# A change to a kernel

A Trainium2 kernel in raw Bass for eight cores. Each change is traced through the code before it is run; then its result is given, and at the end why.

## The inputs

From the reference program:

~~~python
kernel_name = 'mk_hybrid_d1_jaxref_1024_caf3f5'
~~~

The reference program's inputs, by name, type and shape, before any split over the cores:

~~~text
L0_attn_a_x: float32 [8, 4096, 1024]
L0_attn_a_proj_q: float32 [8, 1024, 128]
L0_attn_a_proj_k: float32 [1024, 128]
L0_attn_a_proj_v: float32 [1024, 128]
L0_attn_a_proj_o: float32 [8, 1024, 128]
L0_attn_b_Wk: float32 [1024, 1024]
L0_attn_b_bk: float32 [1024]
L0_attn_b_Wv: float32 [1024, 1024]
L0_attn_b_bv: float32 [1024]
L0_attn_b_ln_g: float32 [1024]
L0_attn_b_ln_b: float32 [1024]
L0_attn_b_Wo: float32 [1024, 1024]
L0_attn_b_bo: float32 [1024]
L0_ffn_w_gate: int32 [3072, 1024]
L0_ffn_w_up: int32 [3072, 1024]
L0_ffn_w_down: int32 [1024, 3072]
~~~

## The kernel

This version passes the check below. Parts that the changes do not touch are left out, as marked.

~~~python
import numpy as np
from contextlib import ExitStack
import concourse.bass as bass
import concourse.mybir as mybir
from concourse.bass_utils import run_bass_kernel_spmd
F32 = mybir.dt.float32
BF16 = mybir.dt.bfloat16
I32 = mybir.dt.int32
AF = mybir.ActivationFunctionType
ALU = mybir.AluOpType
AX = mybir.AxisListType
S, D, HID, NH, DK = 4096, 1024, 3072, 8, 128
NT = S // 128
NQ = 8
EPS = 1e-5
S127 = float(np.float32(1.0 / 127.0))
QUAT_BOUND = [
    (0, [(1, 0, 0), (-1, 1, 1), (-1, 2, 2), (-1, 3, 3)]),
    (1, [(1, 0, 1), (1, 1, 0), (1, 2, 3), (-1, 3, 2)]),
    (2, [(1, 0, 2), (-1, 1, 3), (1, 2, 0), (1, 3, 1)]),
    (3, [(1, 0, 3), (1, 1, 2), (-1, 2, 1), (1, 3, 0)]),
]
QUAT_RETR = [
# ... lines 24 to 27 left out
]
QORDER = [(0, 0, 0), (0, 1, 0), (1, 0, 0), (1, 1, 0), (0, 1, 1), (1, 1, 1), (0, 2, 0), (1, 2, 0),
          (0, 2, 1), (1, 2, 1), (0, 3, 0), (1, 3, 0), (0, 3, 1), (1, 3, 1)]
SLOTS = 19
QHEADS = {6: (0,), 8: (1,), 10: (2,), 12: (3,), 14: (4, 5), 16: (6, 7)}
NB0 = 10
HM = 7
class Slots:
    def __init__(self, sems):
        self.sems, self.n, self.at = sems, [0] * len(sems), {}
    def count(self, key, i):
        self.n[i] += 16
        self.at[key] = (self.sems[i], self.n[i])
        return self.sems[i]
    def wait(self, E, key):
        E.wait_ge(*self.at[key])
def build():
    nc = bass.Bass("TRN2", target_bir_lowering=False, dynamic_dma_scratch_size=16384)
    dx0 = nc.dram_tensor("x0", [S, D], F32, kind="ExternalInput")
    dpq = nc.dram_tensor("pq", [128, NH * 1024], F32, kind="ExternalInput")
    dpk = nc.dram_tensor("pk", [128, 1024], F32, kind="ExternalInput")
    dpv = nc.dram_tensor("pv", [128, 1024], F32, kind="ExternalInput")
    dpo = nc.dram_tensor("po", [128, NH * 1024], F32, kind="ExternalInput")
    dWk = nc.dram_tensor("Wk", [128, 8 * D], F32, kind="ExternalInput")
    dbk = nc.dram_tensor("bk", [1, D], F32, kind="ExternalInput")
    dWv = nc.dram_tensor("Wv", [128, 8 * D], F32, kind="ExternalInput")
    dbv = nc.dram_tensor("bv", [1, D], F32, kind="ExternalInput")
    dlng = nc.dram_tensor("lng", [128, 8], F32, kind="ExternalInput")
    dlnb = nc.dram_tensor("lnb", [128, 8], F32, kind="ExternalInput")
    dWo = nc.dram_tensor("Wo", [128, 8 * D], F32, kind="ExternalInput")
    dbo = nc.dram_tensor("bo", [1, D], F32, kind="ExternalInput")
    dwgu = nc.dram_tensor("wgu", [128, 48 * 1024], I32, kind="ExternalInput")
    dwd = nc.dram_tensor("wd", [128, 24 * 1024], I32, kind="ExternalInput")
    dy = nc.dram_tensor("y", [S, D], F32, kind="ExternalOutput")
    dx1 = nc.dram_tensor("x1s", [S, D], F32)
    dx2 = nc.dram_tensor("x2s", [S, D], F32)
    dx3 = nc.dram_tensor("x3s", [S, D], F32)
    dwgu16 = nc.dram_tensor("wgu16", [128, 48 * 1024], BF16)
    dwd16 = nc.dram_tensor("wd16", [128, 24 * 1024], BF16)
    with ExitStack() as g:
        T = lambda *a: g.enter_context(nc.sbuf_tensor(*a))
        sem = lambda name: g.enter_context(nc.semaphore(name))
# ... lines 70 to 74 left out
        cast = Slots([sem("w_cast0"), sem("w_cast1")])
        NCAST = 18
        def stage_a():
            with ExitStack() as aw:
                TA = lambda *a: aw.enter_context(nc.sbuf_tensor(*a))
# ... lines 80 to 85 left out
                poT = TA("poT", [128, NH * 1024], BF16)
                Q_all = [TA(f"Q_all{i}", [128, NH * 512], BF16) for i in range(2)]
                O_st = [TA(f"O_st{i}", [128, NH * 512], BF16) for i in range(2)]
                NPT = 8
                PT = [TA(f"PT{i}", [128, 1024], BF16) for i in range(NPT)]
                NXB = 6
                xb = [TA(f"xa{i}", [128, D], F32) for i in range(NXB)]
                xn = [TA(f"xna{i}", [128, D], BF16) for i in range(3)]
                bns = [TA(f"bnsa{i}", [128, 12], F32) for i in range(2)]
                mv = TA("mva", [128, 2 * NT], F32)
                rstd = TA("rstda", [128, NT], F32)
                nmr = TA("nmra", [128, NT], F32)
                sq = TA("sq", [128, 512], BF16)
                tot = TA("tot", [32, 512], F32)
                rec = TA("rec", [32, 512], F32)
                ones2d = TA("ones2d", [128, 128], BF16)
# ... lines 102 to 108 left out
                PA = lambda n, w: aw.enter_context(nc.psum_tensor(n, [128, w], F32))
# ... lines 110 to 113 left out
                const_ok = sem("a_const")
                pos_ok = sem("a_pos")
                pkv_ok = sem("a_pkv")
                pq_ok = sem("a_pq")
                po_ok = sem("a_po")
                xl = Slots([sem(f"a_xl{i}") for i in range(NXB)])
                xs = Slots([sem(f"a_xs{i}") for i in range(NXB)])
# ... lines 121 to 146 left out
                qk_ok = sem("a_qk")
                exp_ok = sem("a_exp")
                pv_ok = sem("a_pv")
                s_ok = sem("a_s")
                add_ok = sem("a_add")
                rec_ok = sem("a_rec")
                o_ok = sem("a_o")
                y_ok = sem("a_y")
                res_ok = sem("a_res")
                CONSTS = 7
                def xt_out(t):
                    return bass.AP(xT, t * 128, [[8 * S, 128], [S, 8], [1, 128]])
                def sync(E):
                    def xload(t):
                        if t >= NXB:
                            E.wait_ge(ap_ok, t - NXB + 1)
                        E.dma_start(xb[t % NXB][:, :], dx0[t * 128:(t + 1) * 128, :]).then_inc(
                            xl.count(("n", t), t % NXB), 16)
                    for t in range(NXB - 1):
# ... lines 166 to 168 left out
                    for b in range(NQ):
                        for tt in range(4):
                            t = 4 * b + tt
                            if t < NXB:
                                E.wait_ge(ap_ok, NT)
                            else:
                                xs.wait(E, t - NXB)
                            E.dma_start(xb[t % NXB][:, :], dx0[t * 128:(t + 1) * 128, :]).then_inc(
                                xl.count(("r", t), t % NXB), 16)
                        for tt in range(4):
                            t = 4 * b + tt
                            E.wait_ge(res_ok, 2 * t + 2)
                            E.dma_start(dx1[t * 128:(t + 1) * 128, :], xb[t % NXB][:, :]).then_inc(
                                xs.count(t, t % NXB), 16)
                    for t in range(NT - NXB, NT):
                        xs.wait(E, t)
                def gpsimd(E):
                    E.memset(ceps[:, :], EPS).then_inc(const_ok, 1)
                    E.dma_start(pk_sb[:, :], dpk[:, :]).then_inc(pkv_ok, 16)
                    E.dma_start(pv_sb[:, :], dpv[:, :]).then_inc(pkv_ok, 16)
                    E.memset(ones2d[:, :], 1.0).then_inc(const_ok, 1)
                    E.dma_start(pq_sb[:, :], dpq[:, :]).then_inc(pq_ok, 16)
                    E.memset(ones_col[:, :], 1.0).then_inc(const_ok, 1)
                    E.memset(triu[:, :], 0.0).then_inc(const_ok, 1)
                    E.memset(ident[:, :], 1.0).then_inc(const_ok, 1)
                    E.wait_ge(const_ok, 5)
                    E.affine_select(out=ident[:, :], in_=ident[:, :], compare_op=ALU.is_equal, fill=0.0,
                                    base=0, pattern=[[-1, 128]], channel_multiplier=1).then_inc(const_ok, 1)
                    E.affine_select(out=triu[:, :], in_=triu[:, :], compare_op=ALU.is_gt, fill=1.0,
                                    base=0, pattern=[[-1, 128]], channel_multiplier=1).then_inc(const_ok, 1)
                    E.iota(posi[:, :], pattern=[[128, NT]], base=1, channel_multiplier=1).then_inc(pos_ok, 1)
                    def ksquare(b, heads):
                        E.wait_ge(k_ok, b + 1)
                        if b:
                            E.wait_ge(kn_ps, b)
                        if heads:
                            E.wait_ge(qn_ps, heads)
                        E.tensor_tensor(sq[:, :], K_fm[:, b * 512:(b + 1) * 512],
                                        K_fm[:, b * 512:(b + 1) * 512], ALU.mult).then_inc(ksq_ok, 1)
                    def qsquare(n, blocks=NQ):
                        b, h = n // NH, n % NH
                        E.wait_ge(q_ok, n + 1)
                        if n:
                            E.wait_ge(qn_ps, n)
                        E.wait_ge(kn_ps, blocks)
                        src = Q_all[b % 2][:, h * 512:(h + 1) * 512]
                        E.tensor_tensor(sq[:, :], src, src, ALU.mult).then_inc(qsq_ok, 1)
                    heads = 0
                    for u in range(3, SLOTS, 2):
                        for h in QHEADS.get(u - 1, ()):
                            qsquare(h, (u - 3) // 2)
                            heads += 1
                        ksquare((u - 3) // 2, heads)
                    E.dma_start(poT[:, :], dpo[:, :]).then_inc(po_ok, 16)
                    n = 0
                    for src, dst, k in ((dwgu, dwgu16, 12), (dwd, dwd16, 6)):
                        for i in range(k):
                            qsquare(NH + 2 * n)
                            qsquare(NH + 2 * n + 1)
                            if n >= 2:
                                cast.wait(E, n - 2)
                            E.dma_start(dst[:, i * 4096:(i + 1) * 4096],
                                        src[:, i * 4096:(i + 1) * 4096]).then_inc(cast.count(n, n % 2), 16)
                            n += 1
                    for n in range(NH + 2 * NCAST, NQ * NH):
                        qsquare(n)
                def vector(E):
                    def stats(t):
                        xl.wait(E, ("n", t))
                        b = bns[t % 2]
                        if t >= 2:
                            E.wait_ge(mv_ok, t - 1)
                        E.bn_stats(b[:, 0:6], xb[t % NXB][:, 0:512])
                        E.bn_stats(b[:, 6:12], xb[t % NXB][:, 512:1024]).then_inc(bn_ok, 1)
                        E.wait_ge(bn_ok, t + 1)
                        E.bn_aggr(mv[:, 2 * t:2 * t + 2], b[:, :]).then_inc(mv_ok, 1)
                    def negmean(u):
                        E.wait_ge(rstd_ok, u + 1)
                        E.scalar_tensor_tensor(nmr[:, 2 * u:2 * u + 2], mv[:, 4 * u:4 * u + 4:2], -1.0,
                                               rstd[:, 2 * u:2 * u + 2], ALU.mult, ALU.mult).then_inc(nmr_ok, 1)
                    def knorm(b):
                        E.wait_ge(kn_ps, b + 1)
                        E.tensor_reduce(kmax[:, b:b + 1], psF[:, :], AX.X, ALU.max).then_inc(kn_ok, 1)
                    def qout(n, ps):
                        b, h = n // NH, n % NH
                        E.wait_ge(qps_ok, n + 1)
                        if b >= 2:
                            E.wait_ge(qk_ok, 128 * (b - 1))
                        E.tensor_copy(Q_all[b % 2][:, h * 512:(h + 1) * 512], ps[:, :]).then_inc(q_ok, 1)
                    def qnorm(n, ps):
                        E.wait_ge(qn_ps, n + 1)
                        E.wait_ge(mxq_ok, n // NH)
                        E.tensor_reduce(qmax[:, n % NH:n % NH + 1], ps[:, :], AX.X, ALU.max).then_inc(qn_ok, 1)
                    def bound(b):
                        E.wait_ge(qn_ok, NH * (b + 1))
                        E.tensor_reduce(mxq[:, :], qmax[:, :], AX.X, ALU.max).then_inc(mxq_ok, 1)
                        E.wait_ge(mxq_ok, b + 1)
                        E.wait_ge(kn_ok, NQ + 1)
                        E.wait_ge(crt_ok, b)
                        E.tensor_tensor(bnd[:, :], mxq[:, :], mxk[:, :], ALU.mult).then_inc(csq_ok, 1)
                        E.wait_ge(crt_ok, b + 1)
                        if b >= 2:
                            E.wait_ge(exp_ok, 128 * (b - 1))
                        E.tensor_scalar(negc[b % 2][:, :], bnd[:, :], -1.0, None, ALU.mult).then_inc(negc_ok, 1)
                    def sums(n):
                        E.wait_ge(s_ok, 4 * n + 4)
                        E.wait_ge(add_ok, 4 * n)
                        E.tensor_copy(tot[:, :], psS[0:32, :]).then_inc(add_ok, 1)
                        for i in range(1, 4):
                            E.wait_ge(add_ok, 4 * n + i)
                            E.tensor_tensor(tot[:, :], psS[32 * i:32 * i + 32, :], tot[:, :],
                                            ALU.add).then_inc(add_ok, 1)
                        E.wait_ge(add_ok, 4 * n + 4)
                        E.wait_ge(o_ok, 4 * n)
                        E.reciprocal(rec[:, :], tot[:, :]).then_inc(rec_ok, 1)
                    def scale(n, i):
                        b, h = n // NH, n % NH
                        E.wait_ge(pv_ok, n + 1)
                        E.wait_ge(rec_ok, n + 1)
                        if b >= 2:
                            E.wait_ge(y_ok, NH * (b - 1))
                        E.tensor_tensor(O_st[b % 2][32 * i:32 * i + 32, h * 512:(h + 1) * 512],
                                        psO[n % 2][32 * i:32 * i + 32, :], rec[:, :],
                                        ALU.mult).then_inc(o_ok, 1)
                    def yout(n, ps):
                        t, ds = n // 2, n % 2
                        if ds == 0:
                            xl.wait(E, ("r", t))
                        E.wait_ge(y_ok, n + 1)
                        xh = xb[t % NXB][:, ds * 512:ds * 512 + 512]
                        E.tensor_tensor(xh, ps, xh, ALU.add).then_inc(res_ok, 1)
                    E.wait_ge(pos_ok, 1)
                    E.tensor_copy(rpos[:, :], posi[:, :]).then_inc(pos_ok, 1)
                    for u in range(SLOTS):
# ... lines 303 to 312 left out
                        if u >= 4 and u % 2 == 0:
                            knorm((u - 4) // 2)
                    E.wait_ge(kn_ok, NQ)
                    E.tensor_reduce(mxk[:, :], kmax[:, :], AX.X, ALU.max).then_inc(kn_ok, 1)
                    bound(0)
                    for n in range(NQ * NH):
                        b, h = n // NH, n % NH
                        if n >= NH + 1:
                            yout(n - NH - 1, psF[:, :])
# ... lines 322 to 324 left out
                            scale(n - 1, 1)
                        if b + 1 < NQ:
                            qout(n + NH, psF)
                            qnorm(n + NH, psF)
                        if n:
                            scale(n - 1, 2)
                            scale(n - 1, 3)
                        if h == NH - 1 and b + 1 < NQ:
                            bound(b + 1)
                    yout(NQ * NH - NH - 1, psF[:, :])
                    n = NQ * NH - 1
                    sums(n)
                    for i in range(4):
# ... lines 338 to 340 left out
                def scalar(E):
# ... lines 342 to 346 left out
                    def kout(b):
                        E.wait_ge(kps_ok, b + 1)
                        E.activation(K_fm[:, b * 512:(b + 1) * 512], psL[0][:, 0:512], AF.Identity,
                                     bias=0.0, scale=1.0).then_inc(k_ok, 1)
                    def vout(b):
                        E.wait_ge(vps_ok, b + 1)
                        E.activation(Vt[:, b * 512:(b + 1) * 512], psL[0][:, 512:1024], AF.Identity,
                                     bias=0.0, scale=1.0).then_inc(v_ok, 1)
                    def qout(h):
                        E.wait_ge(qps_ok, h + 1)
                        E.activation(Q_all[0][:, h * 512:(h + 1) * 512], psO[h % 2][:, :], AF.Identity,
                                     bias=0.0, scale=1.0).then_inc(q_ok, 1)
                    def apply(t):
                        E.wait_ge(nmr_ok, t // 2 + 1)
                        if t >= 3:
                            E.wait_ge(tr_ok, t - 2)
                        E.activation(xn[t % 3][:, :], xb[t % NXB][:, :], AF.Identity, bias=nmr[:, t:t + 1],
                                     scale=rstd[:, t:t + 1]).then_inc(ap_ok, 1)
                    def istd(u):
                        E.wait_ge(mv_ok, 2 * u + 2)
# ... lines 367 to 386 left out
                    def root(b):
                        E.wait_ge(csq_ok, b + 1)
                        E.activation(bnd[:, :], bnd[:, :], AF.Ln, bias=0.0, scale=1.0).then_inc(cln_ok, 1)
                        E.wait_ge(cln_ok, b + 1)
                        E.activation(bnd[:, :], bnd[:, :], AF.Exp, bias=0.0, scale=0.5).then_inc(crt_ok, 1)
                    root(0)
                    for b in range(NQ):
                        E.wait_ge(negc_ok, b + 1)
                        for e in range(128 * b, 128 * b + 128):
                            if e % 128 == 126 and b + 1 < NQ:
                                root(b + 1)
                            E.wait_ge(qk_ok, e + 1)
                            if e >= NPT:
                                E.wait_ge(s_ok, (e - NPT) // 4 + 1)
                            E.activation(PT[e % NPT][:, :], psL[e % 2][:, :], AF.Exp, bias=negc[b % 2][:, :],
                                         scale=1.0).then_inc(exp_ok, 1)
                def tensor(E):
                    def qproj(n, ps, cs):
                        b, h = n // NH, n % NH
                        for c in cs:
                            i = E.matmul(ps[:, :], pq_sb[:, (h * 8 + c) * 128:(h * 8 + c) * 128 + 128],
                                         xT[:, c * S + b * 512:c * S + b * 512 + 512],
                                         start=(c == 0), stop=(c == 7))
                        if cs[-1] == 7:
                            i.then_inc(qps_ok, 1)
                    def qnorm(n, ps):
                        E.wait_ge(qsq_ok, n + 1)
                        E.matmul(ps[:, :], ones2d[:, :], sq[:, :], start=True, stop=True).then_inc(qn_ps, 1)
                    def knorm(b):
                        E.wait_ge(ksq_ok, b + 1)
                        E.wait_ge(kn_ok, b)
                        E.matmul(psF[:, :], ones2d[:, :], sq[:, :], start=True, stop=True).then_inc(kn_ps, 1)
                    def turn(t):
                        E.wait_ge(ap_ok, t + 1)
                        if t >= 2:
                            E.wait_ge(xTd_ok if t % 2 else xTa_ok, t // 2)
                        for c in range(8):
                            i = E.transpose(psT[t % 2][:, c * 128:(c + 1) * 128], xn[t % 3][:, c * 128:(c + 1) * 128],
                                            ident[:, :])
                        i.then_inc(tr_ok, 1)
# ... lines 427 to 436 left out
                    def vproj(b, tts):
                        if b:
                            E.wait_ge(v_ok, b)
                        for tt in tts:
                            t = 4 * b + tt
                            for c in range(8):
                                i = E.matmul(psL[0][:, 512 + tt * 128:512 + tt * 128 + 128],
                                             xT[:, c * S + t * 128:c * S + t * 128 + 128],
                                             pv_sb[:, c * 128:(c + 1) * 128],
                                             start=(tt == 0 and c == 0), stop=(tt == 3 and c == 7),
                                             skip_group_check=True)
                        if tts[-1] == 3:
                            i.then_inc(vps_ok, 1)
                    E.wait_ge(const_ok, CONSTS)
                    for u in range(1, SLOTS):
# ... lines 452 to 469 left out
                        if odd:
                            vproj(b, (0, 1))
                        for h in QHEADS.get(u, ()):
                            if h == 0:
                                E.wait_ge(pq_ok, 16)
                            if h >= 2:
                                E.wait_ge(q_ok, h - 1)
                            qproj(h, psO[h % 2], range(8))
                    E.wait_ge(k_ok, NQ)
                    E.wait_ge(v_ok, NQ)
                    def qk(e):
                        b, h, j = e // 128, e // 16 % 8, e % 16
                        if j == 0:
                            E.wait_ge(q_ok, NH * b + h + 1)
                        if e >= 2:
                            E.wait_ge(exp_ok, e - 1)
                        for half in range(2):
                            mt = 2 * j + half
                            i = E.matmul(psL[e % 2][:, half * 512:half * 512 + 512],
                                         K_fm[:, mt * 128:(mt + 1) * 128], Q_all[b % 2][:, h * 512:(h + 1) * 512],
                                         start=True, stop=True)
                        i.then_inc(qk_ok, 1)
                    def pv(e):
                        n, j = e // 16, e % 16
                        E.wait_ge(exp_ok, e + 1)
                        if j == 0:
                            if n == 0:
# ... lines 497 to 503 left out
                                         start=(mt == 0), stop=(mt == NT - 1), skip_group_check=True)
                        if j == 15:
                            i.then_inc(pv_ok, 1)
                    def quad(d):
                        n, k = d // 4, d % 4
                        if k == 0:
                            if n == 0:
                                E.wait_ge(qn_ok, NH)
                            else:
                                E.wait_ge(add_ok, 4 * n)
                        for r in range(8):
                            e, g = 4 * d + r // 2, r % 4
                            i = E.matmul(psS[32 * g:32 * g + 32, :], ones2d[:, 0:32],
                                         PT[e % NPT][:, r % 2 * 512:r % 2 * 512 + 512],
                                         start=(k == 0 and r < 4), stop=(k == 3 and r >= 4),
                                         skip_group_check=True)
                        i.then_inc(s_ok, 1)
                    def yproj(n, ps, hs):
                        b, nsub, ds = n // 8, n % 8 // 2, n % 2
                        for h in hs:
                            i = E.matmul(ps, O_st[b % 2][:, h * 512 + nsub * 128:h * 512 + nsub * 128 + 128],
                                         poT[:, h * 1024 + ds * 512:h * 1024 + ds * 512 + 512],
                                         start=(h == 0), stop=(h == NH - 1))
                        if hs[-1] == NH - 1:
                            i.then_inc(y_ok, 1)
                    QSTEP = {1: (0, 1), 2: (2, 3), 3: (4,), 4: (5,), 5: (6,), 6: (7,)}
                    YSTEP = {11: (0,), 12: (1, 2), 13: (3, 4), 14: (5, 6), 15: (7,)}
                    E.wait_ge(kn_ok, NQ)
                    qk(0)
                    qk(1)
                    for e in range(1024):
# ... lines 535 to 541 left out
                            elif j == 1 and n:
                                E.wait_ge(qn_ok, n + NH)
                            qproj(n + NH, psF, QSTEP[j])
                        if j == 9 and n + NH < NQ * NH:
                            E.wait_ge(q_ok, n + NH + 1)
                            qnorm(n + NH, psF)
                        if j in YSTEP and n >= NH:
                            if j == 11:
                                if n == NH:
                                    E.wait_ge(po_ok, 16)
                                E.wait_ge(o_ok, 4 * NH * (n // NH))
                                if n + NH < NQ * NH:
                                    E.wait_ge(qn_ok, n + NH + 1)
                                else:
                                    E.wait_ge(res_ok, n - NH)
                            yproj(n - NH, psF[:, :], YSTEP[j])
                        if e % 4 == 0 and e:
                            quad(e // 4 - 1)
                    quad(255)
                    E.wait_ge(exp_ok, 1024)
                    E.wait_ge(o_ok, 4 * NQ * NH)
                    for g in range(8):
                        n = NQ * NH - NH + g
# ... lines 565 to 573 left out
        def stage_bcd():
            with ExitStack() as bw:
                TB = lambda *a: bw.enter_context(nc.sbuf_tensor(*a))
                NP, NWR, NX, NXN = 16, 6, 5, 4
# ... lines 578 to 608 left out
                PB = lambda n, w: bw.enter_context(nc.psum_tensor(n, [128, w], F32))
# ... lines 610 to 651 left out
                def fronts(p):
                    return 6 <= p <= 13
                def mids(p):
                    return 7 <= p <= 14
                def norm_block(p):
                    return 0 if p == 5 else p - 6 if 7 <= p <= 13 else None
# ... lines 658 to 673 left out
                def xbuf(s, t):
                    return xb[xb_at[s, t] % NX]
                def tcols(dst, t):
                    return bass.AP(dst, t % 4 * 128, [[4096, 128], [512, 8], [1, 128]])
                def plane(buf, comp):
                    return bass.AP(buf, comp * 256, [[4096, 128], [1024, 4], [1, 256]])
                def flat(buf):
                    return bass.AP(buf, 0, [[1024, 128], [256, 4], [1, 256]])
                def rows(t):
                    return slice(t % NT * 128, t % NT * 128 + 128)
                def sync(E):
                    def xload(s, t):
                        n = xb_at[s, t]
                        if n >= NX:
                            s0, t0 = xb_key[n - NX]
                            if s0 == "e":
                                xs.wait(E, t0)
                                E.wait_ge(ap_ok, xn_at["2", t0] + 1)
                            else:
                                E.wait_ge(ap_ok, xn_at[s0, t0] + 1)
                        if s == "1":
                            rs.wait(E, (t // 4, 0, t % 4))
                            rs.wait(E, (t // 4, 1, t % 4))
                        src = dx1 if s == "B" else dx2
                        E.dma_start(xbuf(s, t)[:, :], src[rows(t), :]).then_inc(xl.count((s, t), n % NX), 16)
                    def turn(s, t, dst):
                        n = xn_at[s, t]
                        E.wait_ge(ap_ok, n + 1)
                        E.dma_start_transpose(out=tcols(dst, t), in_=xn[n % NXN][:, :]).then_inc(
                            tl.count((s, t), n % NXN), 16)
                    def rload(p, ds, i):
                        t = 4 * p + i
                        if p or ds:
                            rs.wait(E, (p - (ds == 0), 1 - ds, i))
                        if p >= 8 and ds == 0:
                            xs.wait(E, t - NT)
                        E.dma_start(xr[i][:, :], (dx1 if p < 8 else dx3)[rows(t), ds * 512:ds * 512 + 512]).then_inc(
                            rl.count((p, ds, i), i), 16)
                    def rstore(p, ds, i):
                        E.wait_ge(res_ok, 8 * p + 4 * ds + i + 1)
                        E.dma_start((dx2 if p < 8 else dy)[rows(4 * p + i), ds * 512:ds * 512 + 512],
                                    xr[i][:, :]).then_inc(rs.count((p, ds, i), i), 16)
                    for t in range(4):
                        xload("B", t)
# ... lines 718 to 762 left out
                    for i in range(4):
                        rs.wait(E, (NP - 1, 1, i))
                def gpsimd(E):
                    E.memset(onesq[:, :], 1.0).then_inc(one_ok, 1)
                    E.memset(row0[:, :], 0.0).then_inc(one_ok, 1)
                    E.wait_ge(one_ok, 2)
                    E.memset(row0[0:1, :], 1.0).then_inc(one_ok, 1)
                    E.memset(carry_bf[:, :], 0.0).then_inc(one_ok, 1)
                    cast.wait(E, NCAST - 2)
                    cast.wait(E, NCAST - 1)
                    for m in range(36 * NP):
                        if m >= NWR:
                            p, i = (m - NWR) // 36, (m - NWR) % 36
                            if i < 24:
                                E.wait_ge(gu_ok, 24 * p + i + 1)
                            elif i % 6 == 5:
                                E.wait_ge(y_ok, 8 * p + 4 * ((i - 24) // 6) + 4)
                            else:
                                E.wait_ge(dn_ok, 10 * p + (i - 24) // 6 * 5 + i % 6 + 1)
                        i = m % 36
                        src = dwgu16[:, i * 2048:(i + 1) * 2048] if i < 24 else \
                            dwd16[:, (i - 24) * 2048:(i - 23) * 2048]
                        E.dma_start(wr[m % NWR][:, :], src).then_inc(wl.count(m, m % NWR), 16)
                        if m == 36:
                            for dst, src in ((bcol, dlnb), (gcol, dlng)):
                                E.dma_start(dst[:, :], src[:, :]).then_inc(cwo_ok, 16)
                            for dst, src in ((bkp, dbk), (bvp, dbv), (carry, dbo)):
                                E.dma_start(dst[:, :], bass.AP(src, 0, [[0, 128], [1, 1024]])).then_inc(cwo_ok, 16)
                        if m % 5 == 0 and 40 <= m < 160:
                            j = (m - 40) // 5
                            dst, src = ((Wgo, dWo), (Wk, dWk), (Wv, dWv))[j // 8]
                            c = slice(j % 8 * 1024, j % 8 * 1024 + 1024)
                            E.dma_start(dst[:, c], src[:, c]).then_inc(cwo_ok if j < 8 else cwk_ok, 16)
                def vector(E):
                    nb = 0
                    def stats(s, t, src):
                        nonlocal nb
                        b = bns[nb % 2]
                        nb += 1
                        E.bn_stats(b[:, 0:6], src[:, 0:512])
                        E.bn_stats(b[:, 6:12], src[:, 512:1024]).then_inc(bn_ok, 1)
                        E.wait_ge(bn_ok, nb)
                        E.bn_aggr(mv[s][:, 2 * t:2 * t + 2], b[:, :]).then_inc(mv_ok[s], 1)
                    def xstats(s, t):
                        xl.wait(E, (s, t))
                        stats(s, t, xbuf(s, t))
                    def negmean(s, t, n, count):
                        E.wait_ge(mv_ok[s], t + n)
                        E.wait_ge(rstd_ok[s], count)
                        E.scalar_tensor_tensor(nmr[s][:, t:t + n], mv[s][:, 2 * t:2 * t + 2 * n:2], -1.0,
                                               rstd[s][:, t:t + n], ALU.mult, ALU.mult).then_inc(nmr_ok[s], 1)
                    def residual(p, ds, i):
                        rl.wait(E, (p, ds, i))
                        E.wait_ge(y_ok, 8 * p + 4 * ds + i + 1)
                        E.scalar_tensor_tensor(xr[i][:, :], psY[i][:, :], S127, xr[i][:, :],
                                               ALU.mult, ALU.add).then_inc(res_ok, 1)
                    def quat(table, i, n, a, out):
                        two, r = i // 14, i % 14
# ... lines 821 to 826 left out
                        if QORDER[r][2]:
                            E.tensor_tensor(plane(out, oc) if j == 3 else flat(s1), flat(s1), flat(s2),
                                            ALU.add if terms[j][0] > 0 else ALU.subtract).then_inc(qs, 1)
                        else:
                            E.tensor_tensor(flat(s2 if j else s1), plane(a, terms[j][1]),
                                            plane(keys, terms[j][2]), ALU.mult).then_inc(qs, 1)
                    def bound(b, i):
                        if i == 0:
                            E.wait_ge(kn_ok, 4 * b + 4)
                        if i == 12 and b:
                            E.wait_ge(ap_ok, xn_at["r", 4 * b - 1] + 1)
                        quat(QUAT_BOUND, i, 2 * b, vals, bb)
                    def retrieve(b, i):
                        if i == 0:
                            E.wait_ge(mem_ok, 4 * b + 4)
                        if i == 12:
                            E.wait_ge(cs_ps, b + 1)
                        quat(QUAT_RETR, i, 2 * b + 1, vals, bb)
# ... lines 845 to 865 left out
                    def unit(b):
                        E.wait_ge(nrl, 2 * b + 2)
                        for c in range(4):
                            E.tensor_tensor(plane(keys, c), plane(keys, c), flat(rn), ALU.mult).then_inc(kn_ok, 1)
# ... lines 870 to 892 left out
                    def ones_plus(b):
                        E.tensor_scalar(r1p[:, 4 * b:4 * b + 4], rstd["1"][:, 4 * b:4 * b + 4],
                                        1.0, None, ALU.add).then_inc(r1p_ok, 1)
# ... lines 896 to 965 left out
                    def root(s, t, n):
                        nonlocal nl
                        E.wait_ge(mv_ok[s], t + n)
                        r = rstd[s][:, t:t + n]
                        E.activation(r, mv[s][:, 2 * t + 1:2 * t + 2 * n:2], AF.Ln, bias=ceps[:, :],
                                     scale=1.0).then_inc(lnx_ok, 1)
                        nl += 1
                        E.wait_ge(lnx_ok, nl)
                        E.activation(r, r, AF.Exp, bias=0.0, scale=-0.5).then_inc(rstd_ok[s], 1)
# ... lines 975 to 981 left out
                    def normal(s, t, count):
                        root(s, t, 4)
                        E.wait_ge(rstd_ok[s], count)
                        for i in range(4):
                            apply(s, t + i, xbuf(s, t + i)[:, :], count)
# ... lines 987 to 1187 left out
def kernel(**inputs):
    nc = build()
    in_maps = _shard_inputs(inputs)
    res = run_bass_kernel_spmd(nc, in_maps, core_ids=list(range(8)))
    return np.stack([r["y"] for r in res.results], axis=0)
~~~

## The check

Each version is built for the chip and then run in the instruction-level simulator with its race detector on. The run must end, and the outputs must be finite and agree with the reference within bounds. A version can fail by a data race, a semaphore race, a deadlock, NaN or inf, wrong values, a read of memory that it has not written, or a refusal by the build. The simulator fills memory that was never written with NaN and refuses most reads of bytes that still belong to an earlier tile.

## Change 1, to the kernel above

~~~diff
--- before.py
+++ after.py
@@ -28,8 +28,14 @@
 ]
 QORDER = [(0, 0, 0), (0, 1, 0), (1, 0, 0), (1, 1, 0), (0, 1, 1), (1, 1, 1), (0, 2, 0), (1, 2, 0),
           (0, 2, 1), (1, 2, 1), (0, 3, 0), (1, 3, 0), (0, 3, 1), (1, 3, 1)]
+POOL_T = [(j, 0) for j in range(11)]
+DVE_T = []
+BATCH = ([(j, 1) for j in range(8)], [(j, 1) for j in range(8, 11)] + [(j, i) for j in range(11, 16) for i in range(2)])
+SQ_AT = 8
+NPA = len(POOL_T) - 1
+NDA = len(DVE_T) + 4
 SLOTS = 19
-QHEADS = {6: (0,), 8: (1,), 10: (2,), 12: (3,), 14: (4, 5), 16: (6, 7)}
+QHEADS = {u: (u - 7,) for u in range(7, 15)}
 NB0 = 10
 HM = 7
 class Slots:
@@ -86,15 +92,17 @@
                 poT = TA("poT", [128, NH * 1024], BF16)
                 Q_all = [TA(f"Q_all{i}", [128, NH * 512], BF16) for i in range(2)]
                 O_st = [TA(f"O_st{i}", [128, NH * 512], BF16) for i in range(2)]
-                NPT = 8
-                PT = [TA(f"PT{i}", [128, 1024], BF16) for i in range(NPT)]
-                NXB = 6
+                NPT, NXB = 11, 6
                 xb = [TA(f"xa{i}", [128, D], F32) for i in range(NXB)]
                 xn = [TA(f"xna{i}", [128, D], BF16) for i in range(3)]
                 bns = [TA(f"bnsa{i}", [128, 12], F32) for i in range(2)]
                 mv = TA("mva", [128, 2 * NT], F32)
                 rstd = TA("rstda", [128, NT], F32)
                 nmr = TA("nmra", [128, NT], F32)
+                PT = [TA(f"PT{i}", [128, 1024], BF16) for i in range(NPT - 3)] + [pk_sb, pv_sb, xn[2]]
+                accp = [xb[4][:, 0:512], xb[4][:, 512:1024]]
+                accd = xb[5][:, 0:512]
+                part = [xn[0][:, 0:512], xn[0][:, 512:1024], xn[1][:, 0:512]]
                 sq = TA("sq", [128, 512], BF16)
                 tot = TA("tot", [32, 512], F32)
                 rec = TA("rec", [32, 512], F32)
@@ -114,7 +122,7 @@
                 const_ok = sem("a_const")
                 pos_ok = sem("a_pos")
                 pkv_ok = sem("a_pkv")
-                pq_ok = sem("a_pq")
+                pql = Slots([sem(f"a_pq{i}") for i in range(2)])
                 po_ok = sem("a_po")
                 xl = Slots([sem(f"a_xl{i}") for i in range(NXB)])
                 xs = Slots([sem(f"a_xs{i}") for i in range(NXB)])
@@ -147,6 +155,8 @@
                 qk_ok = sem("a_qk")
                 exp_ok = sem("a_exp")
                 pv_ok = sem("a_pv")
+                pl_ok = sem("a_pl")
+                da_ok = sem("a_da")
                 s_ok = sem("a_s")
                 add_ok = sem("a_add")
                 rec_ok = sem("a_rec")
@@ -169,25 +179,24 @@
                     for b in range(NQ):
                         for tt in range(4):
                             t = 4 * b + tt
-                            if t < NXB:
+                            if t < 4:
                                 E.wait_ge(ap_ok, NT)
                             else:
-                                xs.wait(E, t - NXB)
-                            E.dma_start(xb[t % NXB][:, :], dx0[t * 128:(t + 1) * 128, :]).then_inc(
-                                xl.count(("r", t), t % NXB), 16)
+                                xs.wait(E, t - 4)
+                            E.dma_start(xb[tt][:, :], dx0[t * 128:(t + 1) * 128, :]).then_inc(
+                                xl.count(("r", t), tt), 16)
                         for tt in range(4):
                             t = 4 * b + tt
                             E.wait_ge(res_ok, 2 * t + 2)
-                            E.dma_start(dx1[t * 128:(t + 1) * 128, :], xb[t % NXB][:, :]).then_inc(
-                                xs.count(t, t % NXB), 16)
-                    for t in range(NT - NXB, NT):
+                            E.dma_start(dx1[t * 128:(t + 1) * 128, :], xb[tt][:, :]).then_inc(
+                                xs.count(t, tt), 16)
+                    for t in range(NT - 4, NT):
                         xs.wait(E, t)
                 def gpsimd(E):
                     E.memset(ceps[:, :], EPS).then_inc(const_ok, 1)
                     E.dma_start(pk_sb[:, :], dpk[:, :]).then_inc(pkv_ok, 16)
                     E.dma_start(pv_sb[:, :], dpv[:, :]).then_inc(pkv_ok, 16)
                     E.memset(ones2d[:, :], 1.0).then_inc(const_ok, 1)
-                    E.dma_start(pq_sb[:, :], dpq[:, :]).then_inc(pq_ok, 16)
                     E.memset(ones_col[:, :], 1.0).then_inc(const_ok, 1)
                     E.memset(triu[:, :], 0.0).then_inc(const_ok, 1)
                     E.memset(ident[:, :], 1.0).then_inc(const_ok, 1)
@@ -214,24 +223,42 @@
                         src = Q_all[b % 2][:, h * 512:(h + 1) * 512]
                         E.tensor_tensor(sq[:, :], src, src, ALU.mult).then_inc(qsq_ok, 1)
                     heads = 0
-                    for u in range(3, SLOTS, 2):
+                    for u in range(3, SLOTS):
                         for h in QHEADS.get(u - 1, ()):
-                            qsquare(h, (u - 3) // 2)
+                            qsquare(h, (u - 2) // 2)
                             heads += 1
-                        ksquare((u - 3) // 2, heads)
+                        if u % 2:
+                            ksquare((u - 3) // 2, heads)
+                        if u < 11:
+                            E.wait_ge(ap_ok, 2 * u - 2)
+                            h = slice((u - 3) * 1024, (u - 2) * 1024)
+                            E.dma_start(pq_sb[:, h], dpq[:, h]).then_inc(pql.count(u - 3, u % 2), 16)
                     E.dma_start(poT[:, :], dpo[:, :]).then_inc(po_ok, 16)
-                    n = 0
-                    for src, dst, k in ((dwgu, dwgu16, 12), (dwd, dwd16, 6)):
-                        for i in range(k):
-                            qsquare(NH + 2 * n)
-                            qsquare(NH + 2 * n + 1)
-                            if n >= 2:
-                                cast.wait(E, n - 2)
-                            E.dma_start(dst[:, i * 4096:(i + 1) * 4096],
-                                        src[:, i * 4096:(i + 1) * 4096]).then_inc(cast.count(n, n % 2), 16)
-                            n += 1
-                    for n in range(NH + 2 * NCAST, NQ * NH):
-                        qsquare(n)
+                    def castw(n):
+                        src, dst, i = (dwgu, dwgu16, n) if n < 12 else (dwd, dwd16, n - 12)
+                        if n >= 2:
+                            cast.wait(E, n - 2)
+                        E.dma_start(dst[:, i * 4096:(i + 1) * 4096],
+                                    src[:, i * 4096:(i + 1) * 4096]).then_inc(cast.count(n, n % 2), 16)
+                    def tile(n, i):
+                        j, half = POOL_T[i]
+                        return PT[(16 * n + j) % NPT][:, half * 512:half * 512 + 512]
+                    def padd(n, i):
+                        E.wait_ge(exp_ok, 16 * n + POOL_T[i][0] + 1)
+                        acc = accp[n % 2]
+                        if NPA * n + i > 1:
+                            E.wait_ge(pl_ok, NPA * n + i - 1)
+                        if i == 1 and n >= 2:
+                            E.wait_ge(da_ok, NDA * (n - 1))
+                        E.tensor_tensor(acc, tile(n, 0) if i == 1 else acc, tile(n, i), ALU.add).then_inc(pl_ok, 1)
+                    E.wait_ge(ap_ok, NT)
+                    for n in range(NQ * NH):
+                        for i in range(1, len(POOL_T)):
+                            padd(n, i)
+                            if POOL_T[i][0] == SQ_AT and n + NH < NQ * NH:
+                                qsquare(n + NH)
+                        if n % 2 and n // 2 < NCAST:
+                            castw(n // 2)
                 def vector(E):
                     def stats(t):
                         xl.wait(E, ("n", t))
@@ -259,20 +286,56 @@
                         E.wait_ge(qn_ps, n + 1)
                         E.wait_ge(mxq_ok, n // NH)
                         E.tensor_reduce(qmax[:, n % NH:n % NH + 1], ps[:, :], AX.X, ALU.max).then_inc(qn_ok, 1)
-                    def bound(b):
+                    def bound_sq(b):
                         E.wait_ge(qn_ok, NH * (b + 1))
                         E.tensor_reduce(mxq[:, :], qmax[:, :], AX.X, ALU.max).then_inc(mxq_ok, 1)
                         E.wait_ge(mxq_ok, b + 1)
                         E.wait_ge(kn_ok, NQ + 1)
                         E.wait_ge(crt_ok, b)
                         E.tensor_tensor(bnd[:, :], mxq[:, :], mxk[:, :], ALU.mult).then_inc(csq_ok, 1)
+                    def bound(b):
                         E.wait_ge(crt_ok, b + 1)
                         if b >= 2:
                             E.wait_ge(exp_ok, 128 * (b - 1))
                         E.tensor_scalar(negc[b % 2][:, :], bnd[:, :], -1.0, None, ALU.mult).then_inc(negc_ok, 1)
+                    def dadd(n, i):
+                        k = NDA * n + i
+                        if i < len(DVE_T):
+                            j, half = DVE_T[i]
+                            E.wait_ge(exp_ok, 16 * n + j + 1)
+                            new = PT[(16 * n + j) % NPT][:, half * 512:half * 512 + 512]
+                        else:
+                            E.wait_ge(pl_ok, NPA * (n + 1))
+                            new = accp[n % 2]
+                        if i == 1:
+                            j, half = DVE_T[0]
+                            old = PT[(16 * n + j) % NPT][:, half * 512:half * 512 + 512]
+                            if n:
+                                E.wait_ge(da_ok, k - 1)
+                        else:
+                            old = accd
+                            E.wait_ge(da_ok, k - 1)
+                        E.tensor_tensor(accd, old, new, ALU.add).then_inc(da_ok, 1)
+                    def split(n):
+                        acc = accd if DVE_T else accp[n % 2]
+                        k = NDA * n + len(DVE_T)
+                        if DVE_T:
+                            E.wait_ge(da_ok, k)
+                        else:
+                            E.wait_ge(pl_ok, NPA * (n + 1))
+                        if n:
+                            E.wait_ge(s_ok, 2 * n)
+                        E.tensor_copy(part[0], acc).then_inc(da_ok, 1)
+                        E.wait_ge(da_ok, k + 1)
+                        E.tensor_tensor(acc, acc, part[0], ALU.subtract).then_inc(da_ok, 1)
+                        E.wait_ge(da_ok, k + 2)
+                        E.tensor_copy(part[1], acc).then_inc(da_ok, 1)
+                        E.wait_ge(da_ok, k + 3)
+                        E.tensor_tensor(part[2], acc, part[1], ALU.subtract).then_inc(da_ok, 1)
                     def sums(n):
-                        E.wait_ge(s_ok, 4 * n + 4)
-                        E.wait_ge(add_ok, 4 * n)
+                        E.wait_ge(s_ok, 2 * n + 2)
+                        if n:
+                            E.wait_ge(rec_ok, n)
                         E.tensor_copy(tot[:, :], psS[0:32, :]).then_inc(add_ok, 1)
                         for i in range(1, 4):
                             E.wait_ge(add_ok, 4 * n + i)
@@ -295,7 +358,7 @@
                         if ds == 0:
                             xl.wait(E, ("r", t))
                         E.wait_ge(y_ok, n + 1)
-                        xh = xb[t % NXB][:, ds * 512:ds * 512 + 512]
+                        xh = xb[t % 4][:, ds * 512:ds * 512 + 512]
                         E.tensor_tensor(xh, ps, xh, ALU.add).then_inc(res_ok, 1)
                     E.wait_ge(pos_ok, 1)
                     E.tensor_copy(rpos[:, :], posi[:, :]).then_inc(pos_ok, 1)
@@ -314,7 +377,9 @@
                             knorm((u - 4) // 2)
                     E.wait_ge(kn_ok, NQ)
                     E.tensor_reduce(mxk[:, :], kmax[:, :], AX.X, ALU.max).then_inc(kn_ok, 1)
+                    bound_sq(0)
                     bound(0)
+                    E.wait_ge(ap_ok, NT)
                     for n in range(NQ * NH):
                         b, h = n // NH, n % NH
                         if n >= NH + 1:
@@ -325,12 +390,20 @@
                             scale(n - 1, 1)
                         if b + 1 < NQ:
                             qout(n + NH, psF)
-                            qnorm(n + NH, psF)
                         if n:
                             scale(n - 1, 2)
                             scale(n - 1, 3)
+                        for i in range(1, len(DVE_T) - 1):
+                            dadd(n, i)
+                        if b + 1 < NQ:
+                            qnorm(n + NH, psF)
+                        if h == NH - 1 and b + 1 < NQ:
+                            bound_sq(b + 1)
+                        for i in range(max(1, len(DVE_T) - 1), len(DVE_T) + 1 if DVE_T else 0):
+                            dadd(n, i)
                         if h == NH - 1 and b + 1 < NQ:
                             bound(b + 1)
+                        split(n)
                     yout(NQ * NH - NH - 1, psF[:, :])
                     n = NQ * NH - 1
                     sums(n)
@@ -393,11 +466,18 @@
                     for b in range(NQ):
                         E.wait_ge(negc_ok, b + 1)
                         for e in range(128 * b, 128 * b + 128):
-                            if e % 128 == 126 and b + 1 < NQ:
+                            if e % 128 == 125 and b + 1 < NQ:
                                 root(b + 1)
                             E.wait_ge(qk_ok, e + 1)
                             if e >= NPT:
-                                E.wait_ge(s_ok, (e - NPT) // 4 + 1)
+                                n, j = (e - NPT) // 16, (e - NPT) % 16
+                                for half in range(2):
+                                    if (j, half) in POOL_T:
+                                        E.wait_ge(pl_ok, NPA * n + max(1, POOL_T.index((j, half))))
+                                    elif (j, half) in DVE_T:
+                                        E.wait_ge(da_ok, NDA * n + max(1, DVE_T.index((j, half))))
+                                    else:
+                                        E.wait_ge(s_ok, 2 * n + 1 + ((j, half) in BATCH[1]))
                             E.activation(PT[e % NPT][:, :], psL[e % 2][:, :], AF.Exp, bias=negc[b % 2][:, :],
                                          scale=1.0).then_inc(exp_ok, 1)
                 def tensor(E):
@@ -470,8 +550,7 @@
                         if odd:
                             vproj(b, (0, 1))
                         for h in QHEADS.get(u, ()):
-                            if h == 0:
-                                E.wait_ge(pq_ok, 16)
+                            pql.wait(E, h)
                             if h >= 2:
                                 E.wait_ge(q_ok, h - 1)
                             qproj(h, psO[h % 2], range(8))
@@ -504,18 +583,19 @@
                                          start=(mt == 0), stop=(mt == NT - 1), skip_group_check=True)
                         if j == 15:
                             i.then_inc(pv_ok, 1)
-                    def quad(d):
-                        n, k = d // 4, d % 4
+                    def batch(n, k):
                         if k == 0:
                             if n == 0:
                                 E.wait_ge(qn_ok, NH)
                             else:
                                 E.wait_ge(add_ok, 4 * n)
-                        for r in range(8):
-                            e, g = 4 * d + r // 2, r % 4
-                            i = E.matmul(psS[32 * g:32 * g + 32, :], ones2d[:, 0:32],
-                                         PT[e % NPT][:, r % 2 * 512:r % 2 * 512 + 512],
-                                         start=(k == 0 and r < 4), stop=(k == 3 and r >= 4),
+                        src = [PT[(16 * n + j) % NPT][:, half * 512:half * 512 + 512] for j, half in BATCH[k]]
+                        if k == 1:
+                            E.wait_ge(da_ok, NDA * (n + 1))
+                            src = src + part
+                        for r in range(len(src)):
+                            i = E.matmul(psS[32 * (r % 4):32 * (r % 4) + 32, :], ones2d[:, 0:32], src[r],
+                                         start=(k == 0 and r < 4), stop=(k == 1 and r >= len(src) - 4),
                                          skip_group_check=True)
                         i.then_inc(s_ok, 1)
                     def yproj(n, ps, hs):
@@ -526,8 +606,8 @@
                                          start=(h == 0), stop=(h == NH - 1))
                         if hs[-1] == NH - 1:
                             i.then_inc(y_ok, 1)
-                    QSTEP = {1: (0, 1), 2: (2, 3), 3: (4,), 4: (5,), 5: (6,), 6: (7,)}
-                    YSTEP = {11: (0,), 12: (1, 2), 13: (3, 4), 14: (5, 6), 15: (7,)}
+                    QSTEP = {1: (0,), 2: (1, 2), 3: (3,), 4: (4,), 5: (5,), 6: (6,), 7: (7,)}
+                    YSTEP = {12: (0, 1), 13: (2, 3), 14: (4, 5), 15: (6, 7)}
                     E.wait_ge(kn_ok, NQ)
                     qk(0)
                     qk(1)
@@ -542,11 +622,11 @@
                             elif j == 1 and n:
                                 E.wait_ge(qn_ok, n + NH)
                             qproj(n + NH, psF, QSTEP[j])
-                        if j == 9 and n + NH < NQ * NH:
+                        if j == 10 and n + NH < NQ * NH:
                             E.wait_ge(q_ok, n + NH + 1)
                             qnorm(n + NH, psF)
                         if j in YSTEP and n >= NH:
-                            if j == 11:
+                            if j == 12:
                                 if n == NH:
                                     E.wait_ge(po_ok, 16)
                                 E.wait_ge(o_ok, 4 * NH * (n // NH))
@@ -555,9 +635,11 @@
                                 else:
                                     E.wait_ge(res_ok, n - NH)
                             yproj(n - NH, psF[:, :], YSTEP[j])
-                        if e % 4 == 0 and e:
-                            quad(e // 4 - 1)
-                    quad(255)
+                        if j == 0 and n:
+                            batch(n - 1, 1)
+                        if j == 8:
+                            batch(n, 0)
+                    batch(NQ * NH - 1, 1)
                     E.wait_ge(exp_ok, 1024)
                     E.wait_ge(o_ok, 4 * NQ * NH)
                     for g in range(8):
~~~

### Trace

1. Hunks in diff order.
 - Constants: `POOL_T` is half 0 of j=0..10, `DVE_T` is empty, `NPA`=10, `NDA`=4. `QHEADS` becomes one head per slot, 7..14.
 - Buffers: `PT` has 11 entries, the last three being `pk_sb`, `pv_sb`, `xn[2]`. `accp` is in `xb[4]`, `part` in `xn[0]` and `xn[1]`.
 - Semaphores: `pq_ok` becomes `pql`, two slots. `pl_ok` and `da_ok` are new.
 - sync: residual loads use `xb[0..3]`.
 - gpsimd: `pq` is loaded in eight slices inside the slot loop. `padd`, `qsquare` and `castw` run in the head loop.
 - vector: `bound` is split in two; `dadd` and `split` are new; `sums` has new waits.
 - scalar: `root` moves to 125, and the `PT` reuse waits change.
 - tensor: `pql.wait`, `batch` for `quad`, new `QSTEP`/`YSTEP`, and `qnorm` at j=10.

2. Coverage of the sums. `BATCH[0]` has 8 tiles. `BATCH[1]` has 3+10=13, and `+ part` makes 16. With 11 pool tiles, 11+8+13=32 halves are each counted once. `start` is set for r<4 of k=0 and `stop` for the last four of k=1, so each of the four quadrants starts once. The three bf16 parts carry the fp32 accumulator. The values hold.

3. Are the borrowed buffers free? `pk_sb` and `pv_sb` are read by the K and V projections. The tensor queue has `E.wait_ge(k_ok, NQ)` and `E.wait_ge(v_ok, NQ)` before `qk(0)`, and each exp waits on `qk_ok`. The transposes of `xn` also precede `qk(0)` on TensorE, whose matmuls complete in program order by the Trainium skill's TensorE page. `xb[4]` is last used by t=28; gpsimd has `E.wait_ge(ap_ok, NT)` before `padd`. The definitions of `pk_sb` and `pv_sb` are left out; their use as 1024-wide matmul operands agrees with `PT`. No overlap is shown.

4. Pool accumulation.
 - n=0, i=1: exp_ok≥2 covers tiles 0 and 1. i=2 waits pl_ok≥1.
 - n=1, i=1 waits pl_ok≥10.
 - n=2, i=1 waits da_ok≥4, the end of `split(0)`, whose `accp[0]` it overwrites.
 - n=63, i=10 brings pl_ok to 640, and `split(63)` waits for 10*64=640.
 All counts agree.

5. Is `PT` overwritten too early? Exp 11 maps to (0,0): pl_ok≥1 and s_ok≥1. Exp 19 maps to (0,8): pl_ok≥8 and s_ok≥2. Exp 22 maps to (0,11): s_ok≥2 for both halves. `batch(0,0)` is issued at e=8 and `batch(0,1)` at e=16, behind the PV matmuls of those tiles on the same in-order queue. Every reuse therefore waits for the pool reader, the sum matmul and PV. Exp 1023 maps to 1012=(63,4): pl_ok≥634, s_ok≥127. That closes it.

6. `split` and `sums`. `split(1)` waits s_ok≥2, so `batch(0,1)` has read `part`. Inside it da_ok climbs k+1, k+2, k+3, each waited for before the dependent operation. `batch(0,1)` waits da_ok≥4. `sums(1)` waits s_ok≥4 and rec_ok≥1, so `tot` has been read. `batch(1,0)` waits add_ok≥4, so `psS` has been read.

7. Is there a cycle in the head loop? For n=1: TensorE at j=0 needs `split(0)`; that needs `padd(0,10)`, hence exp 10, which needs nothing from `batch(0,1)`. Pool's `qsquare(8)` stands after j=8 of n=0, when `qproj` has ended at j=7; TensorE's `qnorm` is at j=10, VectorE's reduction follows, then `split(0)`. For n=7, `bound_sq(1)` precedes `bound(1)`; `root(1)` stands before exp 125, whose predecessors need no batch after `batch(7,0)`. `split(7)` then follows. `yproj` at j=12 waits for `qn_ok`, which does not need that `yproj`. No cycle appears. Parts of the tensor and vector loops are left out.

8. Residual loads: t=4 waits `xs` of t=0, same buffer `xb[0]`, and `yout` reads `xb[t % 4]`. The `xl` and `xs` counters continue per slot, each new DMA issued after the earlier one was waited for. Clean.

9. The slot loop and `sq`. u=8: `qsquare(0, 3)`, with K squares issued at 3, 5, 7. u=9: `qsquare(1, 3)`, then `ksquare(3, 2)`. u=10: `qsquare(2, 4)`. Pool's counts are consistent. The matching order on TensorE and VectorE lies in left-out lines (slots of tensor and vector), so nothing is concluded from it.

10. The `pq` slices: `.then_inc(pql.count(u - 3, u % 2), 16)`. Heads 0, 2, 4, 6 (u=3, 5, 7, 9) use slot 1 with targets 16, 32, 48, 64; heads 1, 3, 5, 7 use slot 0. What orders head 2's DMA after head 0's completion? Pool at u=5 passes `ksquare(1, 0)`, which needs k_ok≥2 and kn_ps≥1, then `E.wait_ge(ap_ok, 8)`. None of these counts depends, in the printed lines, on the `pq` data; the first reader is `qproj(0)` in slot 7. No Pool line waits on `pql`. The first Pool wait that implies head 0 has landed is `qsquare(0)` at u=8, through q_ok≥1. By then head 2 (u=5) and head 4 (u=7) have been issued on the same semaphore.

11. So TensorE's `pql.wait(E, 0)`, a wait for 16, can be met while the sixteen increments come partly from head 0 and partly from head 2. The Trainium skill's DMA page warns of this case: 16 engines each post +1, and two DMAs in flight on one semaphore can satisfy the first one's count early. One issuing queue gives no completion order on that page. The cast path shows the missing guard: `cast.wait(E, n - 2)` stands before each slot's reuse; the `pq` path has only the `ap_ok` pacing. Slot 0 is the same: head 3 (u=6) is issued with head 1 (u=4) not waited for.

12. Could elapsed time close it? A 512 KiB load usually lands before two more slots pass, so values would probably come out right. That is timing and not an order, and a detector that follows orderings would report it. One that treats one queue's DMAs as completing in order would not.

13. Weighing. The accumulation, `PT` reuse and head loop close. The one open fault is `pql`, met in the startup slots: a wait for 16 that increments of different unordered DMAs can meet. The forecast is a semaphore race, with the remaining doubt on how the detector treats DMAs of one queue.

Verdict before the run: it fails with a semaphore race (chance of passing: 29 in 100).

### Result

The version failed with a semaphore race.

~~~text
SemaphoreRace: PE (I-10349) waits for semaphore $106 a_pq1 >= 16, which can be met by Pool (I-254) (incremented it to 16) and also by Pool (I-261) (incremented it to 32): on hardware the wait may pass after either.
~~~

## Trying a fix

Steps 10 and 11 found this fault. PE (I-10349) is the wait of head 0 on `a_pq1`; Pool (I-254) and (I-261) are likely the slices of heads 0 and 2. A repair can make Pool wait for slice u-5 before reusing its slot, on both slots.

~~~diff
--- before.py
+++ after.py
@@ -232,4 +232,6 @@
                         if u < 11:
                             E.wait_ge(ap_ok, 2 * u - 2)
+                            if u >= 5:
+                                pql.wait(E, u - 5)
                             h = slice((u - 3) * 1024, (u - 2) * 1024)
                             E.dma_start(pq_sb[:, h], dpq[:, h]).then_inc(pql.count(u - 3, u % 2), 16)
~~~

From u=5 on, Pool waits for the full count of the slice issued two slots earlier, so each later increment on `a_pq0` or `a_pq1` is ordered after those that TensorE's wait counted. The awaited DMA is already issued and depends on nothing later, so no cycle arises, and no count changes. The remaining risk is a second fault, above all in the left-out order of the startup norms on `sq`. Chance of passing: 84 in 100.

The patched version passed the check.

The run confirms that ordering the slices on each semaphore closes the race, and the check found no second fault behind it; the patched version was not run on a chip. The patch cures the fault and keeps the eight slices. It gives up having more than one slice in flight per semaphore, and Pool's later squares now also stand behind those waits. Eight semaphores, one per slice, would be another mend.

## Why change 1 failed

An increment that a wait for at least a count did not count is safe when it is ordered after the wait, or after the increments that the wait counted. Here the slice of head 2 (u=5), which takes `a_pq1` from 16 to 32, is ordered after neither TensorE's wait for 16 nor the completion of head 0's slice (u=3). The message applies that rule, and the Trainium skill's DMA page supports it: two DMAs in flight on one semaphore can fill each other's count. Before the change `pq` was one DMA on `pq_ok`, so `E.wait_ge(pq_ok, 16)` had nothing else to count.

A chip is exposed too: `qproj` could read weights of `pq_sb` that have not fully arrived. How often that would happen is not run.

The trace in hindsight. Steps 10 and 11 decided it: the targets per slot, the missing Pool wait on `pql`, and the contrast with `cast.wait(E, n - 2)`.

One phrase of step 10 is too strong: q_ok≥1 shows that TensorE passed its wait for 16, and by step 11 that wait can be met before head 0 has landed. The recount agrees with the trace: `NPA` 10, `NDA` 4, 11+8+13=32 halves, 640 pool adds at the end, and pl_ok≥634 with s_ok≥127 for exp 1023.

The result settles the doubt in step 12: for the wait on `a_pq1`, the increments of these two DMAs from one Pool queue are not taken as landing in order. The accumulation, `PT` reuse and head loop of steps 4 to 7 hold in the patched version, which passed with those lines unchanged. Steps 3, 7 and 9 leaned partly on left-out lines and said so. Step 5 did too, since the call of `pv` is not printed, and did not say so.

To carry over. When one load is cut into several DMAs that rotate over a few counting semaphores, check that each later DMA on a semaphore is ordered after the consumer's wait for the earlier count, or after the completion of the DMAs which that wait counts. A wait by the issuing queue for the previous DMA on that semaphore is one way; pacing by a count that implies neither does not make a wait for 16 mean the first slice.
